# Expert phase rebuilt: transposed up-projection written straight to PSUM, per-slot w1 loads, two hT buffers, reordered tensor and vector engine turns

A Trainium2 kernel in raw Bass, reviewed for correctness before it was run.

## The reference

~~~python
import numpy as np
import jax
import jax.numpy as jnp
def _softmax(x, axis=-1):
    return jax.nn.softmax(x, axis=axis)
def _gelu(x):
    return jax.nn.gelu(x, approximate=True)
def _silu(x):
    return jax.nn.silu(x)
def _sigmoid(x):
    return jax.nn.sigmoid(x)
def _layernorm(x, axis=-1, eps=1e-05):
    m = jnp.mean(x, axis=axis, keepdims=True)
    v = jnp.var(x, axis=axis, keepdims=True)
    return (x - m) / jnp.sqrt(v + eps)
def _scatter_add(tgt, idx, src, axis=0):
    return tgt.at[idx].add(src)
def _segment_sum(src, seg, n):
    return jax.ops.segment_sum(src, seg, n)
kernel_name = 'mk_xattn_ffn_d1_seqx_r4_1bffce'
def setup_inputs(seed: int=0):
    np.random.seed(seed)
    _w = jnp.asarray
    def _rec_inputs():
        import jax
        import jax.numpy as jnp
        _rk = jax.random.key(seed)
        x = -0.0002928 + 1 * jax.random.normal(jax.random.fold_in(_rk, 1), (16, 128, 256), jnp.float32)
        _lenS = 128 - jax.random.randint(jax.random.fold_in(_rk, 7), (16,), 0, max(1, 128 // 4) + 1, jnp.int32)
        _lenS2 = 128 - jax.random.randint(jax.random.fold_in(_rk, 8), (16,), 0, max(1, 128 // 4) + 1, jnp.int32)
        _ctx_1024P = jax.random.normal(jax.random.fold_in(_rk, 11), (16, 16, 256), jnp.float32)
        _ctx_1024c = jax.random.dirichlet(jax.random.fold_in(_rk, 511), 0.3 * jnp.ones((16,), jnp.float32), (16, 128))
        _ctx_1024t = jnp.einsum('bsk,bkd->bsd', _ctx_1024c, _ctx_1024P)
        _ctx_1024t = _ctx_1024t * jax.lax.rsqrt(jnp.mean(jnp.square(_ctx_1024t)) + 1e-12) * 0.953939
        ctx_1024 = -1.39393e-06 + 0.999914 * (_ctx_1024t + 0.3 * jax.random.normal(jax.random.fold_in(_rk, 611), (16, 128, 256), jnp.float32))
        return (x, ctx_1024)
    x, ctx_1024 = _rec_inputs()
    def _L0_xattn_setup():
        import jax, jax.numpy as jnp
        import numpy as np
        HIDDEN = 256
        HEADS = 16
        HEAD_DIM = HIDDEN // HEADS
        key = jax.random.key(seed)
        ks = jax.random.split(key, 11)
        B, S = (2, 512)
        s = 1.0 / np.sqrt(HIDDEN)
        return {'query': jax.random.normal(ks[0], (B, S, HIDDEN), jnp.float32), 'key': jax.random.normal(ks[1], (B, S, HIDDEN), jnp.float32), 'value': jax.random.normal(ks[2], (B, S, HIDDEN), jnp.float32), 'Wq': jax.random.normal(ks[3], (HIDDEN, HIDDEN), jnp.float32) * s, 'bq': jnp.zeros((HIDDEN,), jnp.float32), 'Wk': jax.random.normal(ks[4], (HIDDEN, HIDDEN), jnp.float32) * s, 'bk': jnp.zeros((HIDDEN,), jnp.float32), 'Wv': jax.random.normal(ks[5], (HIDDEN, HIDDEN), jnp.float32) * s, 'bv': jnp.zeros((HIDDEN,), jnp.float32), 'Wo': jax.random.normal(ks[6], (HIDDEN, HIDDEN), jnp.float32) * s, 'bo': jnp.zeros((HIDDEN,), jnp.float32)}
    _L0_xattn_all = _L0_xattn_setup()
    _L0_xattn_in = {k: v for k, v in _L0_xattn_all.items() if k in ('Wq', 'bq', 'Wk', 'bk', 'Wv', 'bv', 'Wo', 'bo')}
    del _L0_xattn_all
    def _L0_ffn_setup():
        import jax, jax.numpy as jnp
        import numpy as np
        B, S, H, F, E = (4, 512, 256, 1024, 8)
        key = jax.random.key(seed)
        ks = jax.random.split(key, 8)
        s = 1.0 / np.sqrt(H)
        sf = 1.0 / np.sqrt(F)
        return {'x': jax.random.normal(ks[0], (B, S, H), jnp.float32), 'wr': jax.random.uniform(ks[1], (H, E), jnp.float32, -s, s), 'br': jax.random.uniform(ks[2], (E,), jnp.float32, -s, s), 'w1': jax.random.uniform(ks[3], (E, H, F), jnp.float32, -s, s), 'b1': jax.random.uniform(ks[4], (E, F), jnp.float32, -s, s), 'w2': jax.random.uniform(ks[5], (E, F, H), jnp.float32, -sf, sf), 'b2': jax.random.uniform(ks[6], (E, H), jnp.float32, -sf, sf)}
    _L0_ffn_all = _L0_ffn_setup()
    _L0_ffn_in = {k: v for k, v in _L0_ffn_all.items() if k in ('wr', 'br', 'w1', 'b1', 'w2', 'b2')}
    del _L0_ffn_all
    return {'x': x, 'ctx_1024': ctx_1024, 'L0_xattn_Wq': _L0_xattn_in['Wq'], 'L0_xattn_bq': _L0_xattn_in['bq'], 'L0_xattn_Wk': _L0_xattn_in['Wk'], 'L0_xattn_bk': _L0_xattn_in['bk'], 'L0_xattn_Wv': _L0_xattn_in['Wv'], 'L0_xattn_bv': _L0_xattn_in['bv'], 'L0_xattn_Wo': _L0_xattn_in['Wo'], 'L0_xattn_bo': _L0_xattn_in['bo'], 'L0_ffn_wr': _L0_ffn_in['wr'], 'L0_ffn_br': _L0_ffn_in['br'], 'L0_ffn_w1': _L0_ffn_in['w1'], 'L0_ffn_b1': _L0_ffn_in['b1'], 'L0_ffn_w2': _L0_ffn_in['w2'], 'L0_ffn_b2': _L0_ffn_in['b2']}
def reference(x, ctx_1024, L0_xattn_Wq, L0_xattn_bq, L0_xattn_Wk, L0_xattn_bk, L0_xattn_Wv, L0_xattn_bv, L0_xattn_Wo, L0_xattn_bo, L0_ffn_wr, L0_ffn_br, L0_ffn_w1, L0_ffn_b1, L0_ffn_w2, L0_ffn_b2):
    import jax
    import jax.numpy as jnp
    def _L0_xattn_ref(query, key, value, Wq, bq, Wk, bk, Wv, bv, Wo, bo):
        import jax, jax.numpy as jnp
        import numpy as np
        HIDDEN = 256
        HEADS = 16
        HEAD_DIM = HIDDEN // HEADS
        B, S, _ = query.shape
        Q = query @ Wq.T + bq
        K = key @ Wk.T + bk
        V = value @ Wv.T + bv
        Q = Q.reshape(B, S, HEADS, HEAD_DIM).transpose(0, 2, 1, 3)
        K = K.reshape(B, S, HEADS, HEAD_DIM).transpose(0, 2, 1, 3)
        V = V.reshape(B, S, HEADS, HEAD_DIM).transpose(0, 2, 1, 3)
        scale = jnp.sqrt(jnp.float32(HEAD_DIM))
        energy = jnp.einsum('bhqd,bhkd->bhqk', Q, K) / scale
        attn = jax.nn.softmax(energy, axis=-1)
        x = jnp.einsum('bhqk,bhkd->bhqd', attn, V)
        x = x.transpose(0, 2, 1, 3).reshape(B, S, HIDDEN)
        return x @ Wo.T + bo
    def _L0_ffn_ref(x, wr, br, w1, b1, w2, b2):
        import jax, jax.numpy as jnp
        import numpy as np
        B, S, H, F, E = (4, 512, 256, 1024, 8)
        scores = jnp.einsum('bsh,he->bse', x, wr) + br
        expert_id = jnp.argmax(scores, axis=-1)
        h = jnp.einsum('bsh,ehf->ebsf', x, w1) + b1[:, None, None, :]
        h = jax.nn.gelu(h, approximate=False)
        y = jnp.einsum('ebsf,efh->ebsh', h, w2) + b2[:, None, None, :]
        one_hot = jax.nn.one_hot(expert_id, E, dtype=x.dtype)
        out = jnp.einsum('ebsh,bse->bsh', y, one_hot)
        return out
    x = x + _L0_xattn_ref(_layernorm(x, axis=-1), ctx_1024, ctx_1024, L0_xattn_Wq, L0_xattn_bq, L0_xattn_Wk, L0_xattn_bk, L0_xattn_Wv, L0_xattn_bv, L0_xattn_Wo, L0_xattn_bo)
    x = x + _L0_ffn_ref(_layernorm(x, axis=-1), L0_ffn_wr, L0_ffn_br, L0_ffn_w1, L0_ffn_b1, L0_ffn_w2, L0_ffn_b2)
    return x
_drawn_inputs = setup_inputs
def setup_inputs(seed=0):
    import zlib
    import numpy as np
    out = dict(_drawn_inputs(seed))
    spreads = {'L0_xattn_bq': (0.0, 0.1),
     'L0_xattn_bk': (0.0, 0.8),
     'L0_xattn_bv': (0.0, 0.1),
     'L0_xattn_bo': (0.0, 0.1)}
    factors = {'L0_ffn_b1': 5.143, 'L0_ffn_b2': 3.612}
    for name, (base, spread) in spreads.items():
        noise = np.random.default_rng([zlib.crc32(name.encode()), seed]).standard_normal(out[name].shape)
        drawn = base * np.exp(spread * noise) if base else spread * noise
        out[name] = jnp.asarray(drawn.astype(out[name].dtype))
    for name, factor in factors.items():
        out[name] = (out[name] * factor).astype(out[name].dtype)
    return out
~~~

## The kernel before

This version passed the check below.

Parts that the change does not touch are left out, as marked.

~~~python
from contextlib import ExitStack
import concourse.bass as bass
from concourse import mybir
ALU = mybir.AluOpType
ACT = mybir.ActivationFunctionType
AX_X = mybir.AxisListType.X
F32 = mybir.dt.float32
F16 = mybir.dt.float16
BF16 = mybir.dt.bfloat16
I32 = mybir.dt.int32
class Batch:
    def __init__(self, half, parity):
        self.half, self.p, self.n = half, parity, half * 2 + parity
def cross_attention_moe_kernel(nc, x, ctxT, wqT, bqT, wkT, bkT, wvT, bv, woT, bo, wr, br, w1, b1T, w2, b2, out):
    NB, S, D = x.shape
    P = 128
    KC = D // P
    HEADS = 16
    HD = D // HEADS
    HG = P // HD
    QUAD = 4
    NQ = HEADS // QUAD
    E, _, F = w1.shape
    FC = F // P
    NTOK = NB * S
    TILES = NTOK // P
    SLOTS = (NTOK + E * (P - 1)) // P
    SLOTS_W = SLOTS + SLOTS % 2
    EPS = 1e-5
    SCALE = float(HD) ** -0.5
    NEWTON_STEPS = 3
    NEWTON_OPS = 3 + 3 * NEWTON_STEPS
    RSQRT_MAGIC = 0x5F3759DF
    OUT_OF_BOUNDS = 2 * NTOK
    PARTS = 3
    PRODUCTS = PARTS * (PARTS + 1) // 2
    SR = PRODUCTS * HD
    assert S == P and D == KC * P and E * TILES == P
    with ExitStack() as ctx:
        def sb(name, shape, dt=F32):
            return ctx.enter_context(nc.sbuf_tensor(name, shape, dt))
        def psum(name, shape, dt=F32):
            return ctx.enter_context(nc.psum_tensor(name, shape, dt))
        def sem(name):
            return ctx.enter_context(nc.semaphore(name))
        w1_sb = sb("w1_sb", [P, E, KC, F])
        w2_sb = sb("w2_sb", [P, E, FC, D])
        b1_sb = sb("b1_sb", [P, E * FC])
        wq_sb = sb("wq_sb", [P, KC, D])
        wk_sb = sb("wk_sb", [P, KC, D])
        wv_sb = sb("wv_sb", [P, KC, D])
        wo_sb = sb("wo_sb", [P, KC, D])
        wr_sb = sb("wr_sb", [P, KC, E])
        bq_sb = sb("bq_sb", [P, KC])
        bk_sb = sb("bk_sb", [P, KC])
        bv_sb = sb("bv_sb", [P, D])
        bo_sb = sb("bo_sb", [P, D])
        br_sb = sb("br_sb", [P, E])
        ident = sb("ident", [P, P])
        before = sb("before", [P, P], F16)
        ones = sb("ones", [P, P], F16)
# ... lines 62 to 82 left out
        probs = sb("probs", [P, HEADS, P])
        probsT = sb("probsT", [P, 2, QUAD * P])
        row_max = sb("row_max", [P, HEADS])
        neg_max = sb("neg_max", [P, HEADS])
# ... lines 87 to 110 left out
        PAD = E
# ... lines 112 to 116 left out
        slot_f = sb("slot_f", [P, SLOTS_W])
        passed, passed_n = (probsT[:, i, 0:SLOTS_W * E].rearrange("p (s e) -> p s e", e=E) for i in range(2))
        slot_e = sb("slot_e", [P, SLOTS_W])
        slot_start = sb("slot_start", [P, SLOTS_W])
        slot_e_i = sb("slot_e_i", [P, SLOTS_W], I32)
        slot_c = sb("slot_c", [P, SLOTS_W])
        slot_code = sb("slot_code", [P, SLOTS_W])
        code_hot = sb("code_hot", [P, SLOTS_W], F16)
        ids_T = sb("ids_T", [P, P], F16)
        ids = sb("ids", [P, SLOTS_W])
        ids_pad = sb("ids_pad", [P, SLOTS_W])
        gather_i = sb("gather_i", [P, SLOTS_W], I32)
        scatter_i = sb("scatter_i", [P, SLOTS_W], I32)
        g_idx = sb("g_idx", [P, 2, 1], I32)
        s_idx = sb("s_idx", [P, 2, 1], I32)
        spare = v_diag[:].rearrange("p b c h s -> p (b c h s)")
        gathered = spare[:, 0:4 * D].rearrange("p (b d) -> p b d", b=2)
        xeT = spare[:, 4 * D:6 * D].rearrange("p (b c s) -> p b c s", b=2, c=KC)
        hT = spare[:, 6 * D:6 * D + F].rearrange("p (c s) -> p c s", c=FC)
        h_sb = probsT[:].rearrange("p b k -> p (b k)")
        y_sb = record[:, 0].rearrange("p (b d) -> p b d", b=2)
        x1_b2 = record[:, 1].rearrange("p (b d) -> p b d", b=2)
        b2_sb = stacks[:].rearrange("p o h c s -> p (o h c s)").bitcast(F32)[:, 0:E * D]
        banks = [psum(f"bank{i}", [P, 512]) for i in range(8)]
        S_BANK, O_BANK, T_BANK = banks[0:3], banks[3], banks[4:6]
        Y_BANK = banks[2:4]
        BANK_A, BANK_B = banks[6], banks[7]
        records = nc.dram_tensor("records", [NTOK, 2 * D], F32).ap()
        q_turn, k_turn = (nc.dram_tensor(n, [PARTS * HD, HG * KC * P], BF16).ap() for n in ("q_turn", "k_turn"))
        names = """consts_pool consts_dve wq_in wk_in wv_in wo_in wr_in bias_in w1_in w2_in b2_in
            xb_done k_split q_split k_parted q_parted k_turned q_turned k_stacked q_stacked k_ready v_ready v_taken xT_ready xT_taken q_ready q_taken
            stats1 aggr1 stats2 aggr2 newton xn_done xn2_done scores_ready max_done neg_done exp_done
            probsT_ready probsT_taken values_weighed recip_done recip_d_done rT_ready rT_taken oT_done
            y_ready x1_done x2T_ready x2T_taken logits_ready logits_taken
            onehot_done rank_ready code_done place_hot_done codes_done code_tok_pool code_tok_dve total_ready table ids_T_ready ids_T_done
            ids_ready ids_taken index_done slots_done
            idx_copied scattered xeT_ready xeT_taken h_ready h_taken hT_ready gelu_done ye_ready ye_done
            b2_done""".split()
        sm = {n: sem(n) for n in names}
        x_in = [sem("x_in0"), sem("x_in1")]
        xb_in = [sem("xb_in0"), sem("xb_in1")]
        ctx_in = [sem("ctx_in0"), sem("ctx_in1")]
        record_out = [sem("record_out0"), sem("record_out1")]
        gathered_in = [sem("gathered_in0"), sem("gathered_in1")]
        y_out = [sem("y_out0"), sem("y_out1")]
        STACKED = 16 * PARTS
        DVE_ROWS = 10
        EARLY = range(NQ - 1)
        def held(eng, value):
            return value if isinstance(value, int) else eng.to_reg(value)
        def steps(eng, first, step, last):
            def run(b, nxt, after, prev, before):
                seq = [Batch(*v) if v is not None else None for v in (b, nxt, after, prev, before)]
                step(*seq)
            first()
            run((0, 0), (0, 1), (1, 0), None, None)
            run((0, 1), (1, 0), (1, 1), (0, 0), None)
            run((1, 0), (1, 1), (2, 0), (0, 1), (0, 0))
            with eng.Fori(1, NB // 2 - 2) as j:
                run((j, 1), (j + 1, 0), (j + 1, 1), (j, 0), (j - 1, 1))
                run((j + 1, 0), (j + 1, 1), (j + 2, 0), (j, 1), (j, 0))
# ... lines 178 to 182 left out
        def slots(eng, body):
            assert SLOTS % 2 == 1
            body(0, 0, 0)
            with eng.Fori(0, SLOTS // 2) as j:
                body(j * 2 + 1, 1, j)
                body(j * 2 + 2, 0, j + 1)
        block = ctx.enter_context(nc.Block())
        @block.sync
        def _(sp):
            def load(b):
                sp.dma_start(ctx_sb[:, b.p], ctxT[bass.ds(b.n, 1)].rearrange("o (c p) s -> p (o c) s", p=P)).then_inc(ctx_in[b.p], 16)
                sp.dma_start(x_sb[:, b.p], x[bass.ds(b.n, 1)].rearrange("o p d -> p (o d)")).then_inc(x_in[b.p], 16)
            def load_third(old):
                sp.wait_ge(sm["v_ready"], old.n + 1)
                sp.wait_ge(sm["xn_done"], old.n + 1)
                load(Batch(old.half + 1, old.p))
            def load_residual(b):
                if not (isinstance(b.n, int) and b.n < 2):
                    sp.wait_ge(sm["x1_done"], b.n - 1)
                sp.dma_start(xb_sb[:, b.p], x[bass.ds(b.n, 1)].rearrange("o p d -> p (o d)")).then_inc(xb_in[b.p], 16)
            def turn_parts(b, parts, turned, split, parted, turn, stacked):
                out = turned.rearrange("(t d) (h f) -> t h d f", t=PARTS, h=HG)
                for i in range(PARTS):
                    if i == 0:
                        first_part, before_it = held(sp, b.n + 1), held(sp, b.n * STACKED)
                        sp.wait_ge(sm[split], first_part)
                        if not (isinstance(b.n, int) and b.n == 0):
                            sp.wait_ge(sm[stacked], before_it)
                    else:
                        sp.wait_ge(sm[parted], b.n * PARTS + (i + 1))
                    sp.dma_start(out[i], parts[:, i]).then_inc(sm[turn], 16)
            def stack(b, dst, turned, turn, stacked, is_q):
                done, scored = held(sp, (b.n + 1) * STACKED), held(sp, b.n * NQ)
                sp.wait_ge(sm[turn], done)
                if not (isinstance(b.n, int) and b.n == 0):
                    sp.wait_ge(sm["scores_ready"], scored)
                row = 0
                for i in range(PARTS):
                    n = (PARTS - i) * HD
                    if is_q:
                        src = turned.rearrange("(t d) f -> t d f", t=PARTS)[i:i + 1].broadcast_to([PARTS - i, HD, HG * KC * P])
                    else:
                        src = turned[0:n]
                    sp.dma_start(dst[row:row + n].rearrange("p h c s -> p (h c s)"), src).then_inc(sm[stacked], 16)
                    row += n
            def turn(b):
# ... lines 229 to 233 left out
            def save_record(b):
                sp.wait_ge(sm["xn2_done"], b.n + 1)
                sp.dma_start(records[bass.ds(b.n * P, P), :], record[:, b.p]).then_inc(record_out[b.p], 16)
            def first():
                for b, names in ((Batch(0, 0), (("wk_in", wk_sb, wkT), ("wv_in", wv_sb, wvT), ("wq_in", wq_sb, wqT))),
                                 (Batch(0, 1), (("wo_in", wo_sb, woT),))):
                    load(b)
                    for name, dst, src in names:
                        sp.dma_start(dst[:], src.rearrange("(c p) n -> p c n", p=P)).then_inc(sm[name], 16)
                sp.dma_start(wr_sb[:], wr.rearrange("(c p) e -> p c e", p=P)).then_inc(sm["wr_in"], 16)
                turn(Batch(0, 0))
                stacks_of(Batch(0, 0))
                load_third(Batch(0, 0))
                turn(Batch(0, 1))
            def step(b, nxt, after, prev, before):
                if nxt is not None:
                    stacks_of(nxt)
                load_residual(b)
                if before is not None:
                    save_record(before)
                if not isinstance(b.n, int) or b.n + 3 < NB:
                    load_third(nxt)
                if after is not None:
                    turn(after)
            def last(prev, b):
                save_record(prev)
                save_record(b)
                sp.dma_start(b2_sb, b2.rearrange("(o n) -> o n", o=1).broadcast_to([P, E * D])).then_inc(sm["b2_in"], 16)
            steps(sp, first, step, last)
        @block.gpsimd
        def _(pool):
            g = nc.gpsimd
            g.memset(v_diag[:], 0.0)
            g.memset(ident[:], 0.0)
            g.memset(before[:], 1.0)
            g.memset(ends[:], 0.0).then_inc(sm["consts_pool"], 1)
            pool.wait_ge(sm["consts_pool"], 1)
            g.affine_select(out=ident[:], in_=ident[:], compare_op=ALU.not_equal, fill=1.0, base=0,
                            pattern=[[-1, P]], channel_multiplier=1)
            g.affine_select(out=before[:], in_=before[:], compare_op=ALU.is_ge, fill=0.0, base=-1,
                            pattern=[[1, P]], channel_multiplier=-1)
            g.memset(ones[:], 1.0)
# ... lines 276 to 279 left out
            g.iota(tok_i[:], pattern=[[P, NB]], base=1, channel_multiplier=1)
            g.iota(slot_i[:], pattern=[[1, SLOTS_W]], base=0, channel_multiplier=0).then_inc(sm["consts_pool"], 1)
            pool.wait_ge(sm["consts_pool"], 2)
            g.tensor_copy(iota_row[:], iota_i[:])
            g.tensor_copy(iota_part[:], iota_part_i[:])
            g.tensor_copy(rev[:], rev_i[:])
            g.tensor_copy(tok1[:], tok_i[:])
            g.tensor_copy(slot_f[:], slot_i[:]).then_inc(sm["consts_pool"], 1)
            def add_bo(b):
                pool.wait_ge(xb_in[b.p], (b.half + 1) * 16)
# ... lines 290 to 299 left out
            def first():
                pool.wait_ge(sm["bias_in"], 16 * 6)
                for b in (Batch(0, 0), Batch(0, 1)):
                    split(b, kT, k_parts, "k_split", "k_parted")
# ... lines 304 to 310 left out
            def scatter(s, p, j):
                if not (isinstance(j, int) and j == 0):
                    pool.wait_ge(y_out[p], j * 16)
                g.tensor_copy(s_idx[:, p], scatter_i[:, bass.ds(s, 1)]).then_inc(sm["scattered"], 1)
                count = held(pool, s + 1)
                pool.wait_ge(sm["index_done"], 2)
                pool.wait_ge(sm["scattered"], count)
                pool.wait_ge(sm["ye_done"], count)
                g.indirect_dma_start(out=out[:, :], out_offset=bass.IndirectOffsetOnAxis(ap=s_idx[:, p], axis=0),
                                     in_=y_sb[:, p], in_offset=None, bounds_check=NTOK - 1, oob_is_err=False)\
                    .then_inc(y_out[p], 16)
            def gather(s, p, wait_used=True):
                if wait_used:
                    pool.wait_ge(sm["b2_done"], s - 1)
                    pool.wait_ge(sm["xeT_taken"], s - 1)
                g.tensor_copy(g_idx[:, p], gather_i[:, bass.ds(s, 1)]).then_inc(sm["idx_copied"], 1)
                copied = held(pool, s + 1)
                pool.wait_ge(sm["index_done"], 1)
                pool.wait_ge(sm["idx_copied"], copied)
                g.indirect_dma_start(out=gathered[:, p], out_offset=None, in_=records[:, :],
                                     in_offset=bass.IndirectOffsetOnAxis(ap=g_idx[:, p], axis=0))\
                    .then_inc(gathered_in[p], 16)
            pool.wait_ge(sm["codes_done"], 1)
# ... lines 334 to 344 left out
            scatter(1, 1, 0)
            with pool.Fori(1, (SLOTS - 2) // 2) as j:
                gather(j * 2 + 2, 0)
                scatter(j * 2, 0, j)
                gather(j * 2 + 3, 1)
                scatter(j * 2 + 1, 1, j)
            done = (SLOTS - 2) // 2 * 2
            for s in range(done, SLOTS):
                if s + 2 < SLOTS:
                    gather(s + 2, s % 2)
                scatter(s, s % 2, s // 2)
            pool.wait_ge(y_out[0], 16 * ((SLOTS + 1) // 2))
            pool.wait_ge(y_out[1], 16 * (SLOTS // 2))
        @block.scalar
        def _(act):
            a = nc.scalar
            def rep(v, n):
                return v.rearrange("(o n) -> o n", o=1).broadcast_to([P, n])
            act.dma_start(bk_sb[:], bkT).then_inc(sm["bias_in"], 16)
            act.dma_start(bq_sb[:], bqT).then_inc(sm["bias_in"], 16)
            act.dma_start(bv_sb[:], rep(bv, D)).then_inc(sm["bias_in"], 16)
            act.dma_start(bo_sb[:], rep(bo, D)).then_inc(sm["bias_in"], 16)
            act.dma_start(br_sb[:], rep(br, E)).then_inc(sm["bias_in"], 16)
            act.dma_start(b1_sb[:], b1T).then_inc(sm["bias_in"], 16)
            def load_expert(b):
                e = bass.ds(b.half, 1)
                if b.p == 0:
                    act.dma_start(w1_sb[:, e].rearrange("p o c f -> p (o c) f"),
                                  w1[e].rearrange("o (c p) f -> p (o c) f", p=P)).then_inc(sm["w1_in"], 16)
                else:
                    act.dma_start(w2_sb[:, e].rearrange("p o c d -> p (o c) d"),
                                  w2[e].rearrange("o (c p) d -> p (o c) d", p=P)).then_inc(sm["w2_in"], 16)
            def exps(b, q):
                act.wait_ge(sm["neg_done"], b.n * NQ + (q + 1))
                for i in range(QUAD):
                    h = QUAD * q + i
                    ins = a.activation(probs[:, h], S_BANK[q % 3][:, P * i:P * (i + 1)], ACT.Exp, scale=SCALE,
                                       bias=neg_max[:, h:h + 1], accum_out=sums[:, b.p, h:h + 1])
                ins.then_inc(sm["exp_done"], 1)
            def take_split(b, ready, turned, split, bank, bias, whole, parts):
                act.wait_ge(sm[ready], b.n + 1)
                if not (isinstance(b.n, int) and b.n == 0):
                    act.wait_ge(sm[turned], b.n * STACKED)
                for c in range(KC):
                    a.activation(parts[:, 0, P * c:P * (c + 1)], bank[:, P * c:P * (c + 1)], ACT.Identity,
# ... lines 390 to 397 left out
            def take_xT(b):
                act.wait_ge(sm["xT_ready"], b.n + 1)
                a.copy(xnT[:], BANK_A[:, 0:D].rearrange("p (c s) -> p c s", c=KC)).then_inc(sm["xT_taken"], 1)
            def take_x2T(b):
                act.wait_ge(sm["x2T_ready"], b.n + 1)
                a.copy(x2T[:], BANK_B[:, 0:D].rearrange("p (c s) -> p c s", c=KC)).then_inc(sm["x2T_taken"], 1)
            def take_probsT(b, q):
                act.wait_ge(sm["probsT_ready"], b.n * NQ + (q + 1))
                if q >= 2:
                    act.wait_ge(sm["values_weighed"], b.n * NQ + (q - 1))
                elif not (isinstance(b.n, int) and b.n == 0):
                    act.wait_ge(sm["values_weighed"], b.n * NQ + (q - 1))
                a.copy(probsT[:, q % 2], T_BANK[q % 2][:]).then_inc(sm["probsT_taken"], 1)
            def take_rT(b):
                act.wait_ge(sm["rT_ready"], b.n + 1)
                a.copy(recipsT[:], O_BANK[:, D:2 * D].rearrange("p (c s) -> p c s", c=KC)).then_inc(sm["rT_taken"], 1)
            def first():
                act.wait_ge(sm["bias_in"], 16 * 6)
                for b in (Batch(0, 0), Batch(0, 1)):
                    take_k(b)
# ... lines 418 to 438 left out
                take_rT(b)
                if nxt is not None:
                    exps(nxt, 1)
                    exps(nxt, 2)
            def last(prev, b):
                take_x2T(prev)
                take_x2T(b)
            steps(act, first, step, last)
            with nc.scalar.register("slot_expert_act") as reg:
                def expert_gelu(s, p, j):
                    a.reg_load(reg, slot_e_i[0:1, bass.ds(s, 1)])
                    e = nc.s_assert_within(a.snap(reg), 0, E - 1)
                    for c in range(FC):
                        if c % 4 == 0:
                            act.wait_ge(sm["hT_ready"], s * 2 + (c // 4 + 1))
                        ins = a.activation(hT[:, c], T_BANK[c // 4][:, P * (c % 4):P * (c % 4 + 1)], ACT.Gelu,
                                           bias=b1_sb[:, bass.ds(e * FC + c, 1)])
                        if c % 4 == 3:
                            ins.then_inc(sm["gelu_done"], 1)
                act.wait_ge(sm["slots_done"], 1)
                slots(act, expert_gelu)
        @block.vector
        def _(dve):
            v = nc.vector
            LN2, LN1 = 0, 1
            def stats_of(src, col, name, count):
                count = held(dve, count)
                v.bn_stats(stats[:, col], src).then_inc(sm["stats" + name], 1)
                dve.wait_ge(sm["consts_dve"], 1)
                dve.wait_ge(sm["stats" + name], count)
                v.bn_aggr(mean_var[:, col], stats[:, col]).then_inc(sm["aggr" + name], 1)
            def stats_x(b):
                dve.wait_ge(x_in[b.p], (b.half + 1) * 16)
                if not isinstance(b.n, int) or b.n > 0:
                    dve.wait_ge(sm["xn_done"], b.n)
                stats_of(x_sb[:, b.p], LN1, "1", b.n + 1)
# ... lines 475 to 492 left out
            def maxima(b, q):
                dve.wait_ge(sm["scores_ready"], b.n * NQ + (q + 1))
                hs = slice(QUAD * q, QUAD * (q + 1))
                v.tensor_reduce(row_max[:, hs], S_BANK[q % 3][:].rearrange("p (h k) -> p h k", k=P), AX_X,
                                ALU.max).then_inc(sm["max_done"], 1)
                dve.wait_ge(sm["max_done"], b.n * NQ + (q + 1))
                v.tensor_scalar(neg_max[:, hs], row_max[:, hs], -SCALE, None, ALU.mult).then_inc(sm["neg_done"], 1)
            def residual(b):
                dve.wait_ge(sm["y_ready"], b.n + 1)
                dve.wait_ge(sm["xb_done"], b.n + 1)
                if not isinstance(b.n, int) or b.n >= 2:
                    dve.wait_ge(record_out[b.p], b.half * 16)
                v.tensor_tensor(record[:, b.p, 0:D], BANK_A[:, 0:D], xb_sb[:, b.p], ALU.add)\
# ... lines 506 to 531 left out
            def first():
                v.memset(mean_var[:], 1.0).then_inc(sm["consts_dve"], 1)
                dve.wait_ge(sm["consts_dve"], 1)
                b = Batch(0, 0)
                stats_x(b)
                dve.wait_ge(sm["aggr1"], 1)
                inverse_roots(0)
                normalize(xn[:], x_sb[:, 0], LN1, sm["xn_done"])
                dve.wait_ge(sm["consts_pool"], 3)
                dve.wait_ge(sm["bias_in"], 16 * 6)
                take_v(b)
                stats_x(Batch(0, 1))
# ... lines 544 to 641 left out
            link_over(v.tensor_reduce(slot_start[:], passed_n[:], AX_X, ALU.add), 8)
            v.tensor_scalar(slot_e_i[:], slot_e[:], float(E - 1), None, ALU.min).then_inc(sm["slots_done"], 1)
            link_over(v.tensor_tensor(slot_c[:], slot_f[:], slot_start[:], ALU.subtract), 9)
            link_over(v.scalar_tensor_tensor(out=slot_code[:], in0=slot_e[:], scalar=float(TILES), in1=slot_c[:],
# ... lines 646 to 653 left out
            dve.wait_ge(sm["ids_ready"], 1)
            v.tensor_copy(ids[:], BANK_A[:, 0:SLOTS_W]).then_inc(sm["ids_taken"], 1)
            dve.wait_ge(sm["ids_taken"], 1)
            v.tensor_scalar(gather_i[:], ids[:], -1.0, 0.0, ALU.add, ALU.max).then_inc(sm["index_done"], 1)
            link(v.tensor_scalar(ids_pad[:], ids[:], 0.0, float(OUT_OF_BOUNDS), ALU.is_equal, ALU.mult))
            v.scalar_tensor_tensor(out=scatter_i[:], in0=ids[:], scalar=-1.0, in1=ids_pad[:],
                                   op0=ALU.add, op1=ALU.add).then_inc(sm["index_done"], 1)
            with nc.vector.register("slot_expert_dve") as reg:
                def take_xe(s, p):
                    dve.wait_ge(sm["xeT_ready"], s + 1)
                    v.tensor_copy(xeT[:, p], BANK_A[:, 0:D].rearrange("p (c s) -> p c s", c=KC))\
                        .then_inc(sm["xeT_taken"], 1)
                def take_h(s):
                    for c in range(2):
                        dve.wait_ge(sm["h_ready"], s * 2 + (c + 1))
                        v.tensor_copy(h_sb[:, 512 * c:512 * (c + 1)], S_BANK[c][:]).then_inc(sm["h_taken"], 1)
                def add_b2(s, p, j):
                    v.reg_load(reg, slot_e_i[0:1, bass.ds(s, 1)])
                    e = nc.s_assert_within(v.snap(reg), 0, E - 1)
                    dve.wait_ge(gathered_in[p], (j + 1) * 16)
                    v.tensor_tensor(x1_b2[:, p], gathered[:, p, 0:D], b2_sb[:, bass.ds(e * D, D)], ALU.add)\
                        .then_inc(sm["b2_done"], 1)
                def finish(s, p, j):
                    dve.wait_ge(sm["b2_done"], s + 1)
                    dve.wait_ge(sm["ye_ready"], s + 1)
                    if not (isinstance(j, int) and j == 0):
                        dve.wait_ge(y_out[p], j * 16)
                    v.tensor_tensor(y_sb[:, p], x1_b2[:, p], Y_BANK[p][:, 0:D], ALU.add)\
                        .then_inc(sm["ye_done"], 1)
                def turn(s, p, j, more=True):
                    take_h(s + 1)
                    finish(s, p, j)
                    if more:
                        take_xe(s + 2, p)
                        dve.wait_ge(sm["ye_done"], s + 1)
                        add_b2(s + 2, p, j + 1)
                dve.wait_ge(sm["b2_in"], 16)
                for s in range(2):
                    take_xe(s, s)
                    add_b2(s, s, 0)
                take_h(0)
                turn(0, 0, 0)
                turn(1, 1, 0)
                with dve.Fori(1, SLOTS // 2 - 1) as j:
                    turn(j * 2, 0, j)
                    turn(j * 2 + 1, 1, j)
                j = SLOTS // 2 - 1
                turn(j * 2, 0, j)
                turn(j * 2 + 1, 1, j, False)
                finish(SLOTS - 1, 0, j + 1)
        @block.tensor
        def _(pe):
            t = nc.tensor
# ... lines 707 to 717 left out
            def turn_x(b):
                pe.wait_ge(sm["xn_done"], b.n + 1)
                for c in range(KC):
                    ins = t.transpose(BANK_A[:, P * c:P * (c + 1)], xn[:, P * c:P * (c + 1)], ident[:])
                ins.then_inc(sm["xT_ready"], 1)
            def project_q(b):
# ... lines 724 to 729 left out
            def scores(b, qs):
# ... lines 731 to 733 left out
                for q in qs:
                    if q == NQ - 1:
                        pe.wait_ge(sm["exp_done"], b.n * NQ + 1)
                    elif q == 0 and not (isinstance(b.n, int) and b.n == 0):
                        pe.wait_ge(sm["exp_done"], b.n * NQ)
                    for i in range(QUAD):
                        c, h = divmod(q * QUAD + i, HG)
                        ins = t.matmul(S_BANK[q % 3][:, P * i:P * (i + 1)], q_stack[0:SR, h, c], k_stack[0:SR, h, c],
                                       start=True, stop=True)
                    ins.then_inc(sm["scores_ready"], 1)
# ... lines 744 to 778 left out
            def first():
                b = Batch(0, 0)
                pe.wait_ge(sm["wk_in"], 16)
                project_k(b)
                pe.wait_ge(sm["consts_pool"], 3)
                turn_x(b)
                pe.wait_ge(sm["wv_in"], 16)
                pe.wait_ge(sm["k_split"], 1)
                project_v(b)
                pe.wait_ge(sm["wq_in"], 16)
                project_q(b)
                nxt = Batch(0, 1)
# ... lines 791 to 795 left out
                scores(b, range(NQ))
                pe.wait_ge(sm["wo_in"], 16)
                pe.wait_ge(sm["wr_in"], 16)
            def step(b, nxt, after, prev, before):
                start = b.n if isinstance(b.n, int) else NB
# ... lines 801 to 834 left out
                if before is not None:
                    if after is not None:
                        pe.wait_ge(sm["k_split"], after.n + 1)
                    elif nxt is not None:
                        pe.wait_ge(sm["v_taken"], nxt.n + 1)
                    else:
                        pe.wait_ge(sm["x2T_taken"], b.n - 2)
                    turn_x2(before)
# ... lines 843 to 846 left out
                if before is not None:
                    if after is not None:
                        pe.wait_ge(sm["q_split"], after.n + 1)
                    else:
                        pe.wait_ge(sm["x1_done"], b.n)
                    route(before)
# ... lines 853 to 872 left out
            ins.then_inc(sm["rank_ready"], 1)
            for b in range(NB):
                if b < DVE_ROWS:
                    pe.wait_ge(sm["code_tok_dve"], b + 1)
                else:
                    pe.wait_ge(sm["code_tok_pool"], b + 1 - DVE_ROWS)
                pe.wait_ge(sm["place_hot_done"], b + 1)
                ins = t.matmul(BANK_B[:, 0:P], code_tok[:, b], place_hot[:, b], start=(b == 0), stop=(b == NB - 1))
            ins.then_inc(sm["ids_T_ready"], 1)
            pe.wait_ge(sm["ids_T_done"], 1)
            pe.wait_ge(sm["code_done"], 1)
            t.matmul(BANK_A[:, 0:SLOTS_W], ids_T[:], code_hot[:], start=True, stop=True).then_inc(sm["ids_ready"], 1)
            pe.wait_ge(sm["w1_in"], 16 * E)
            pe.wait_ge(sm["w2_in"], 16 * E)
            pe.wait_ge(sm["ids_taken"], 1)
            pe.wait_ge(sm["slots_done"], 1)
            def turn_xe(s, p, j):
                pe.wait_ge(gathered_in[p], (j + 1) * 16)
                if not (isinstance(s, int) and s == 0):
                    pe.wait_ge(sm["xeT_taken"], s)
                for c in range(KC):
                    ins = t.transpose(BANK_A[:, P * c:P * (c + 1)], gathered[:, p, D + P * c:D + P * (c + 1)], ident[:])
                ins.then_inc(sm["xeT_ready"], 1)
            def up(s, p, e):
                pe.wait_ge(sm["xeT_taken"], s + 1)
                for n in range(2):
                    for c in range(KC):
                        ins = t.matmul(S_BANK[n][:], xeT[:, p, c],
                                       w1_flat[:, bass.ds(e * (KC * F) + (c * F + 512 * n), 512)],
                                       start=(c == 0), stop=(c == KC - 1))
                    ins.then_inc(sm["h_ready"], 1)
            def turn_h(s):
                for c in range(FC):
                    if c % 4 == 0:
                        pe.wait_ge(sm["h_taken"], s * 2 + (c // 4 + 1))
                    ins = t.transpose(T_BANK[c // 4][:, P * (c % 4):P * (c % 4 + 1)], h_sb[:, P * c:P * (c + 1)],
                                      ident[:])
                    if c % 4 == 3:
                        ins.then_inc(sm["hT_ready"], 1)
            def down(s, p, e):
                for c in range(FC):
                    if c % 4 == 0:
                        pe.wait_ge(sm["gelu_done"], s * 2 + (c // 4 + 1))
                    ins = t.matmul(Y_BANK[p][:, 0:D], hT[:, c],
                                   w2_flat[:, bass.ds(e * (FC * D) + c * D, D)],
                                   start=(c == 0), stop=(c == FC - 1))
                ins.then_inc(sm["ye_ready"], 1)
            w1_flat = w1_sb[:].rearrange("p e c f -> p (e c f)")
            w2_flat = w2_sb[:].rearrange("p e c d -> p (e c d)")
            with nc.tensor.register("slot_expert_0") as reg0, nc.tensor.register("slot_expert_1") as reg1:
                def expert_of(reg, s):
                    t.reg_load(reg, slot_e_i[0:1, bass.ds(s, 1)])
                    return nc.s_assert_within(t.snap(reg), 0, E - 1)
                turn_xe(0, 0, 0)
                turn_xe(1, 1, 0)
                up(0, 0, expert_of(reg0, 0))
                turn_h(0)
                assert SLOTS % 2 == 1
                with pe.Fori(0, SLOTS // 2 - 1) as j:
                    s = j * 2
                    up(s + 1, 1, expert_of(reg1, s + 1))
                    down(s, 0, expert_of(reg0, s))
                    turn_xe(s + 2, 0, j + 1)
                    turn_h(s + 1)
                    up(s + 2, 0, expert_of(reg0, s + 2))
                    down(s + 1, 1, expert_of(reg1, s + 1))
                    turn_xe(s + 3, 1, j + 1)
                    turn_h(s + 2)
                s = SLOTS - 3
                up(s + 1, 1, expert_of(reg1, s + 1))
                down(s, 0, expert_of(reg0, s))
                turn_xe(s + 2, 0, s // 2 + 1)
                turn_h(s + 1)
                up(s + 2, 0, expert_of(reg0, s + 2))
                down(s + 1, 1, expert_of(reg1, s + 1))
                turn_h(s + 2)
                down(s + 2, 0, expert_of(reg0, s + 2))
def kernel(x, ctx_1024, L0_xattn_Wq, L0_xattn_bq, L0_xattn_Wk, L0_xattn_bk, L0_xattn_Wv, L0_xattn_bv, L0_xattn_Wo,
           L0_xattn_bo, L0_ffn_wr, L0_ffn_br, L0_ffn_w1, L0_ffn_b1, L0_ffn_w2, L0_ffn_b2):
    import numpy as np
    import concourse.bacc as bacc
    from concourse.bass_utils import run_bass_kernel_spmd as run
    x = np.asarray(x)
    E, F = np.asarray(L0_ffn_b1).shape
    arrays = {
        "x": x,
        "ctxT": np.asarray(ctx_1024).transpose(0, 2, 1),
        "wqT": np.asarray(L0_xattn_Wq).T, "bqT": np.asarray(L0_xattn_bq).reshape(-1, 128).T,
# ... lines 961 to 963 left out
        "wr": L0_ffn_wr, "br": L0_ffn_br,
        "w1": L0_ffn_w1, "b1T": np.asarray(L0_ffn_b1).reshape(E * F // 128, 128).T,
        "w2": L0_ffn_w2, "b2": np.asarray(L0_ffn_b2).reshape(-1),
    }
    arrays = {k: np.ascontiguousarray(v) for k, v in arrays.items()}
    nc = bacc.Bacc("TRN2", target_bir_lowering=False, num_devices=1)
    args = [nc.dram_tensor(f"in_{k}", v.shape, F32, kind="ExternalInput").ap() for k, v in arrays.items()]
    out = nc.dram_tensor("out", [x.shape[0] * x.shape[1], x.shape[2]], F32, kind="ExternalOutput").ap()
# ... lines 972 to 975 left out
~~~

## The change

The expert phase now computes the hidden layer already transposed, with w1 chunks stationary and `xeT` moving. The copies through `h_sb` and the PE transposes of `turn_h` therefore disappear, and Gelu reads the product directly from PSUM. Two pairs of banks (`H_BANK`) and two `hT` buffers let `up` of the next slot run beside Gelu and `down` of the current one. The resident 64 KiB-per-partition w1 is replaced by a two-slot buffer that the sync queue fills with each slot's expert. `take_xe` and `turn_xe` move earlier so that the next slot's input is ready sooner.

~~~diff
--- before.py
+++ after.py
@@ -42,9 +42,9 @@
         def psum(name, shape, dt=F32):
             return ctx.enter_context(nc.psum_tensor(name, shape, dt))
         def sem(name):
             return ctx.enter_context(nc.semaphore(name))
-        w1_sb = sb("w1_sb", [P, E, KC, F])
+        w1_slot = sb("w1_slot", [P, 2, KC, F])
         w2_sb = sb("w2_sb", [P, E, FC, D])
         b1_sb = sb("b1_sb", [P, E * FC])
         wq_sb = sb("wq_sb", [P, KC, D])
         wk_sb = sb("wk_sb", [P, KC, D])
@@ -131,33 +131,34 @@
         s_idx = sb("s_idx", [P, 2, 1], I32)
         spare = v_diag[:].rearrange("p b c h s -> p (b c h s)")
         gathered = spare[:, 0:4 * D].rearrange("p (b d) -> p b d", b=2)
         xeT = spare[:, 4 * D:6 * D].rearrange("p (b c s) -> p b c s", b=2, c=KC)
-        hT = spare[:, 6 * D:6 * D + F].rearrange("p (c s) -> p c s", c=FC)
-        h_sb = probsT[:].rearrange("p b k -> p (b k)")
+        hT = spare[:, 6 * D:6 * D + 2 * F].rearrange("p (b c s) -> p b c s", b=2, c=FC)
         y_sb = record[:, 0].rearrange("p (b d) -> p b d", b=2)
         x1_b2 = record[:, 1].rearrange("p (b d) -> p b d", b=2)
         b2_sb = stacks[:].rearrange("p o h c s -> p (o h c s)").bitcast(F32)[:, 0:E * D]
         banks = [psum(f"bank{i}", [P, 512]) for i in range(8)]
         S_BANK, O_BANK, T_BANK = banks[0:3], banks[3], banks[4:6]
         Y_BANK = banks[2:4]
+        H_BANK = (banks[0:2], banks[4:6])
         BANK_A, BANK_B = banks[6], banks[7]
         records = nc.dram_tensor("records", [NTOK, 2 * D], F32).ap()
         q_turn, k_turn = (nc.dram_tensor(n, [PARTS * HD, HG * KC * P], BF16).ap() for n in ("q_turn", "k_turn"))
-        names = """consts_pool consts_dve wq_in wk_in wv_in wo_in wr_in bias_in w1_in w2_in b2_in
+        names = """consts_pool consts_dve wq_in wk_in wv_in wo_in wr_in bias_in w2_in b2_in
             xb_done k_split q_split k_parted q_parted k_turned q_turned k_stacked q_stacked k_ready v_ready v_taken xT_ready xT_taken q_ready q_taken
             stats1 aggr1 stats2 aggr2 newton xn_done xn2_done scores_ready max_done neg_done exp_done
             probsT_ready probsT_taken values_weighed recip_done recip_d_done rT_ready rT_taken oT_done
             y_ready x1_done x2T_ready x2T_taken logits_ready logits_taken
             onehot_done rank_ready code_done place_hot_done codes_done code_tok_pool code_tok_dve total_ready table ids_T_ready ids_T_done
             ids_ready ids_taken index_done slots_done
-            idx_copied scattered xeT_ready xeT_taken h_ready h_taken hT_ready gelu_done ye_ready ye_done
+            idx_copied scattered xeT_ready xeT_taken hT_ready gelu_done ye_ready ye_done
             b2_done""".split()
         sm = {n: sem(n) for n in names}
         x_in = [sem("x_in0"), sem("x_in1")]
         xb_in = [sem("xb_in0"), sem("xb_in1")]
         ctx_in = [sem("ctx_in0"), sem("ctx_in1")]
         record_out = [sem("record_out0"), sem("record_out1")]
+        w1_in = [sem("w1_in0"), sem("w1_in1")]
         gathered_in = [sem("gathered_in0"), sem("gathered_in1")]
         y_out = [sem("y_out0"), sem("y_out1")]
         STACKED = 16 * PARTS
         DVE_ROWS = 10
@@ -259,8 +260,23 @@
                 save_record(prev)
                 save_record(b)
                 sp.dma_start(b2_sb, b2.rearrange("(o n) -> o n", o=1).broadcast_to([P, E * D])).then_inc(sm["b2_in"], 16)
             steps(sp, first, step, last)
+            with nc.sync.register("slot_expert_sp") as reg:
+                def load_up_weights(s, p, j):
+                    sp.reg_load(reg, slot_e_i[0:1, bass.ds(s, 1)])
+                    e = nc.s_assert_within(sp.snap(reg), 0, E - 1)
+                    if not (isinstance(j, int) and j == 0):
+                        sp.wait_ge(sm["hT_ready"], (s - 1) * 2)
+                    sp.dma_start(w1_slot[:, p], w1[bass.ds(e, 1)].rearrange("o (c p) f -> p (o c) f", p=P))\
+                        .then_inc(w1_in[p], 16)
+                sp.wait_ge(sm["slots_done"], 1)
+                load_up_weights(0, 0, 0)
+                load_up_weights(1, 1, 0)
+                with sp.Fori(1, SLOTS // 2) as j:
+                    load_up_weights(j * 2, 0, j)
+                    load_up_weights(j * 2 + 1, 1, j)
+                load_up_weights(SLOTS - 1, 0, SLOTS // 2)
         @block.gpsimd
         def _(pool):
             g = nc.gpsimd
             g.memset(v_diag[:], 0.0)
@@ -367,12 +383,9 @@
             act.dma_start(br_sb[:], rep(br, E)).then_inc(sm["bias_in"], 16)
             act.dma_start(b1_sb[:], b1T).then_inc(sm["bias_in"], 16)
             def load_expert(b):
                 e = bass.ds(b.half, 1)
-                if b.p == 0:
-                    act.dma_start(w1_sb[:, e].rearrange("p o c f -> p (o c) f"),
-                                  w1[e].rearrange("o (c p) f -> p (o c) f", p=P)).then_inc(sm["w1_in"], 16)
-                else:
+                if b.p == 1:
                     act.dma_start(w2_sb[:, e].rearrange("p o c d -> p (o c) d"),
                                   w2[e].rearrange("o (c p) d -> p (o c) d", p=P)).then_inc(sm["w2_in"], 16)
             def exps(b, q):
                 act.wait_ge(sm["neg_done"], b.n * NQ + (q + 1))
@@ -447,12 +460,14 @@
             with nc.scalar.register("slot_expert_act") as reg:
                 def expert_gelu(s, p, j):
                     a.reg_load(reg, slot_e_i[0:1, bass.ds(s, 1)])
                     e = nc.s_assert_within(a.snap(reg), 0, E - 1)
+                    if not (isinstance(s, int) and s < 2):
+                        act.wait_ge(sm["ye_ready"], s - 1)
                     for c in range(FC):
                         if c % 4 == 0:
                             act.wait_ge(sm["hT_ready"], s * 2 + (c // 4 + 1))
-                        ins = a.activation(hT[:, c], T_BANK[c // 4][:, P * (c % 4):P * (c % 4 + 1)], ACT.Gelu,
+                        ins = a.activation(hT[:, p, c], H_BANK[p][c // 4][:, P * (c % 4):P * (c % 4 + 1)], ACT.Gelu,
                                            bias=b1_sb[:, bass.ds(e * FC + c, 1)])
                         if c % 4 == 3:
                             ins.then_inc(sm["gelu_done"], 1)
                 act.wait_ge(sm["slots_done"], 1)
@@ -662,12 +677,8 @@
                 def take_xe(s, p):
                     dve.wait_ge(sm["xeT_ready"], s + 1)
                     v.tensor_copy(xeT[:, p], BANK_A[:, 0:D].rearrange("p (c s) -> p c s", c=KC))\
                         .then_inc(sm["xeT_taken"], 1)
-                def take_h(s):
-                    for c in range(2):
-                        dve.wait_ge(sm["h_ready"], s * 2 + (c + 1))
-                        v.tensor_copy(h_sb[:, 512 * c:512 * (c + 1)], S_BANK[c][:]).then_inc(sm["h_taken"], 1)
                 def add_b2(s, p, j):
                     v.reg_load(reg, slot_e_i[0:1, bass.ds(s, 1)])
                     e = nc.s_assert_within(v.snap(reg), 0, E - 1)
                     dve.wait_ge(gathered_in[p], (j + 1) * 16)
@@ -680,19 +691,18 @@
                         dve.wait_ge(y_out[p], j * 16)
                     v.tensor_tensor(y_sb[:, p], x1_b2[:, p], Y_BANK[p][:, 0:D], ALU.add)\
                         .then_inc(sm["ye_done"], 1)
                 def turn(s, p, j, more=True):
-                    take_h(s + 1)
+                    if more:
+                        take_xe(s + 2, p)
                     finish(s, p, j)
                     if more:
-                        take_xe(s + 2, p)
                         dve.wait_ge(sm["ye_done"], s + 1)
                         add_b2(s + 2, p, j + 1)
                 dve.wait_ge(sm["b2_in"], 16)
                 for s in range(2):
                     take_xe(s, s)
                     add_b2(s, s, 0)
-                take_h(0)
                 turn(0, 0, 0)
                 turn(1, 1, 0)
                 with dve.Fori(1, SLOTS // 2 - 1) as j:
                     turn(j * 2, 0, j)
@@ -881,9 +891,8 @@
             ins.then_inc(sm["ids_T_ready"], 1)
             pe.wait_ge(sm["ids_T_done"], 1)
             pe.wait_ge(sm["code_done"], 1)
             t.matmul(BANK_A[:, 0:SLOTS_W], ids_T[:], code_hot[:], start=True, stop=True).then_inc(sm["ids_ready"], 1)
-            pe.wait_ge(sm["w1_in"], 16 * E)
             pe.wait_ge(sm["w2_in"], 16 * E)
             pe.wait_ge(sm["ids_taken"], 1)
             pe.wait_ge(sm["slots_done"], 1)
             def turn_xe(s, p, j):
@@ -892,61 +901,51 @@
                     pe.wait_ge(sm["xeT_taken"], s)
                 for c in range(KC):
                     ins = t.transpose(BANK_A[:, P * c:P * (c + 1)], gathered[:, p, D + P * c:D + P * (c + 1)], ident[:])
                 ins.then_inc(sm["xeT_ready"], 1)
-            def up(s, p, e):
+            def up(s, p, j):
+                pe.wait_ge(w1_in[p], (j + 1) * 16)
                 pe.wait_ge(sm["xeT_taken"], s + 1)
-                for n in range(2):
+                if not (isinstance(s, int) and s < 2):
+                    pe.wait_ge(sm["gelu_done"], (s - 1) * 2)
+                for f in range(FC):
                     for c in range(KC):
-                        ins = t.matmul(S_BANK[n][:], xeT[:, p, c],
-                                       w1_flat[:, bass.ds(e * (KC * F) + (c * F + 512 * n), 512)],
+                        ins = t.matmul(H_BANK[p][f // 4][:, P * (f % 4):P * (f % 4 + 1)],
+                                       w1_slot[:, p, c, P * f:P * (f + 1)], xeT[:, p, c],
                                        start=(c == 0), stop=(c == KC - 1))
-                    ins.then_inc(sm["h_ready"], 1)
-            def turn_h(s):
-                for c in range(FC):
-                    if c % 4 == 0:
-                        pe.wait_ge(sm["h_taken"], s * 2 + (c // 4 + 1))
-                    ins = t.transpose(T_BANK[c // 4][:, P * (c % 4):P * (c % 4 + 1)], h_sb[:, P * c:P * (c + 1)],
-                                      ident[:])
-                    if c % 4 == 3:
+                    if f % 4 == 3:
                         ins.then_inc(sm["hT_ready"], 1)
             def down(s, p, e):
                 for c in range(FC):
                     if c % 4 == 0:
                         pe.wait_ge(sm["gelu_done"], s * 2 + (c // 4 + 1))
-                    ins = t.matmul(Y_BANK[p][:, 0:D], hT[:, c],
+                    ins = t.matmul(Y_BANK[p][:, 0:D], hT[:, p, c],
                                    w2_flat[:, bass.ds(e * (FC * D) + c * D, D)],
                                    start=(c == 0), stop=(c == FC - 1))
                 ins.then_inc(sm["ye_ready"], 1)
-            w1_flat = w1_sb[:].rearrange("p e c f -> p (e c f)")
             w2_flat = w2_sb[:].rearrange("p e c d -> p (e c d)")
             with nc.tensor.register("slot_expert_0") as reg0, nc.tensor.register("slot_expert_1") as reg1:
                 def expert_of(reg, s):
                     t.reg_load(reg, slot_e_i[0:1, bass.ds(s, 1)])
                     return nc.s_assert_within(t.snap(reg), 0, E - 1)
                 turn_xe(0, 0, 0)
                 turn_xe(1, 1, 0)
-                up(0, 0, expert_of(reg0, 0))
-                turn_h(0)
+                up(0, 0, 0)
                 assert SLOTS % 2 == 1
                 with pe.Fori(0, SLOTS // 2 - 1) as j:
                     s = j * 2
-                    up(s + 1, 1, expert_of(reg1, s + 1))
+                    up(s + 1, 1, j)
+                    turn_xe(s + 2, 0, j + 1)
                     down(s, 0, expert_of(reg0, s))
-                    turn_xe(s + 2, 0, j + 1)
-                    turn_h(s + 1)
-                    up(s + 2, 0, expert_of(reg0, s + 2))
+                    up(s + 2, 0, j + 1)
+                    turn_xe(s + 3, 1, j + 1)
                     down(s + 1, 1, expert_of(reg1, s + 1))
-                    turn_xe(s + 3, 1, j + 1)
-                    turn_h(s + 2)
                 s = SLOTS - 3
-                up(s + 1, 1, expert_of(reg1, s + 1))
+                up(s + 1, 1, s // 2)
+                turn_xe(s + 2, 0, s // 2 + 1)
                 down(s, 0, expert_of(reg0, s))
-                turn_xe(s + 2, 0, s // 2 + 1)
-                turn_h(s + 1)
-                up(s + 2, 0, expert_of(reg0, s + 2))
+                up(s + 2, 0, s // 2 + 1)
                 down(s + 1, 1, expert_of(reg1, s + 1))
-                turn_h(s + 2)
                 down(s + 2, 0, expert_of(reg0, s + 2))
 def kernel(x, ctx_1024, L0_xattn_Wq, L0_xattn_bq, L0_xattn_Wk, L0_xattn_bk, L0_xattn_Wv, L0_xattn_bv, L0_xattn_Wo,
            L0_xattn_bo, L0_ffn_wr, L0_ffn_br, L0_ffn_w1, L0_ffn_b1, L0_ffn_w2, L0_ffn_b2):
     import numpy as np
~~~

## The check

The check is the build for the chip, then a run in the instruction-level simulator with its race detector on. The run must end, and the outputs must be finite and agree with the reference within bounds. The ways it can end:

A. it passes
B. a data race: two accesses to the same memory (SBUF, PSUM or DRAM) that nothing orders, a PSUM bank conflict among them
C. a semaphore race: a wait that different increments can meet, or an increment or clear that is not ordered with a wait and can change what the wait sees
D. deadlock or hang: instructions wait on each other for ever, whether the build finds the cycle, the simulator stops, or the run times out
E. NaN or inf turns up in an output or on the way
F. wrong values: finite, but they differ from the reference by more than the check allows
G. a read of memory that was never written or still holds another tile's data, or an access out of bounds
H. the build refuses the kernel: no space, an operand or instruction that the hardware rules do not allow, or a check of the builder such as low-precision accumulation
I. the chip stops the program with an error

## The review, before the run

Sizes: SLOTS = 3064 // 128 = 23, so slots 0 to 22 run, 12 on parity 0 and 11 on parity 1.

**w1_slot.** SP fills it and PE reads it.
- Reuse waits `hT_ready >= (s - 1) * 2`, which is exactly the end of `up(s-2)`.
- `up` waits `w1_in[p] >= (j + 1) * 16`. The loop and tail arguments give 12*16 for slot 22 and 11*16 for slot 21, matching the loads.
- Load s+2 cannot issue before `up(s)` has consumed load s. Two DMAs are never in flight on one semaphore.
- `slot_e_i` is read after `slots_done`.

**H_BANK.** PE writes it and ACT reads it.
- `up(s)` waits `gelu_done >= (s - 1) * 2`, the end of Gelu s-2.
- Inside a slot, ACT reads the first bank while PE writes the second.
- Groups within a bank run one after another, so each `start=(c == 0)` clears only the bits of closed groups. The Trainium skill's PSUM page says that the data stays.
- Banks 4 and 5 were last read by ACT in attention, and PE has already waited for those copies.

**hT.** ACT waits `ye_ready >= s - 1`, so `down(s-2)` has finished reading that half. `spare` is now used up to column 3584. The old layout needed 2560, which implies two v_diag parities of 2048 each, 4096 in all.

**Layout and numerics.** `w1_slot` chunk [d, f] stationary times `xeT` [d, s] gives [f, s]. The per-partition bias `e * FC + c` still fits. It is fp32 throughout.

**xeT and gathered.** `take_xe(s+2)` waits for `turn_xe(s+2)`, which PE issues after `up(s+1)`, hence after `up(s)`. `gather` still waits on `b2_done` and `xeT_taken`.

**Deadlock.** `turn_xe(s+2)` needs `gather(s+2)`. That needs `add_b2(s)`, which follows `finish(s-2)` and `down(s-2)`, both earlier. In the visible Pool loop, gather precedes scatter, so moving `take_xe` before `finish` closes no cycle.

**Y_BANK: least trust.** PE's `down(s)` writes `Y_BANK[p]`, and DVE's `finish(s-2)` reads it. `down` has no direct wait on `ye_done`.

In the old code the order was indirect. DVE ran `finish(s)` and then `take_xe(s + 2, p)`, and `up(s+2)` waited `xeT_taken >= s + 3`. So `down(s+2)` followed `finish(s)`.

The new `turn` runs `take_xe(s + 2, p)` before `finish(s, p, j)`. That signal no longer covers the read.

In steady state another edge replaces it. Before `down(k)`, PE runs `up(k+1)`, which waits for `take_xe(k+1)`. DVE runs that in turn(k-1), after all of turn(k-2), including its `ye_done` wait. This covers k up to 21.

In the tail there is no `up(23)`. PE runs `up(22)`, `down(21)`, `down(22)`.
- `up(22)` waits `xeT_taken >= 23`, signalled by `take_xe(22)` at the head of turn(20), before `finish(20)`.
- `down(21)` and `down(22)` wait only on `gelu_done`. Gelu 22 depends only on `hT_ready` and on `ye_ready >= 21`, both signalled by PE.
- `gather(22)` depends on `add_b2(20)`, hence on `finish(18)`, which is too early.
- After `finish(20)`, DVE signals `ye_done` 21 and `b2_done` 23. Neither reaches PE before `down(22)`.

So `down(22)` writes bank 2 with no order against DVE's read of bank 2 in `finish(20)`. `finish(20)` will normally be long over, because `up(22)` and `down(21)` lie between, so the values would probably be right. A race detector that follows semaphores must still report the pair. On the chip, the same PSUM page says that access by two engines to one bank and quadrant at the same time is a collision, not something the hardware arbitrates. A PE wait on `ye_done >= 21` before the last `down` would restore the order.

Chances: A 11%, B 80%, C 2%, D 2%, E 0.5%, F 1%, G 1%, H 2%, I 0.5%.
Forecast: B.

## The result

The version failed with a data race.

~~~text
PsumBankConflict: PSUM bank conflict (core 0): PE WRITE(bank2) and the earlier DVE READ(bank2) both use PSUM bank 2, partitions 0-31, and nothing orders them: the earlier instruction is DVE instruction #690 and engine PE is only synchronized with DVE instructions through #689. Two engines may not access one 2048-byte PSUM bank within the same 32-partition quadrant at the same time, reads included and whether or not their bytes overlap (here partitions 0-127 on DVE and 0-127 on PE): the bank is one single-ported RAM per partition and the hardware does not arbitrate. On trn2 the NEFF runs to completion and NRT reports TRAINIUM_NC_ERROR_TYPE_PSUM_COLLISION (NRT_EXEC_COMPLETED_WITH_ERR, code 1004), a colliding read can return corrupted data and a colliding Activation or DVE write is mostly dropped; measured for every pairing of a PE write, an Activation read or write and a DVE read or write in one block, clean across quadrants and across banks. Order the two with a semaphore wait, or put them on different banks. (neuron-cc's scheduler fences such pairs, in a pass concourse does not run; Tile serializes the accesses to each PSUM bank.)
Prior Instruction I-2600 : DVE TensorTensor wait:S[y_out0]>=160 out=[dt.float32@record_set:[[1024, 128], [1, 256]]] in=[dt.float32@record_set+512:[[1024, 128], [1, 256]], dt.float32@bank2_set:[[512, 128], [1, 256]]] op=AluOpType.add  update:S[ye_done]++1
Current Instruction I-4021 :  PE Matmult out=[dt.float32@bank2_set:[[512, 128], [1, 256]]] in=[dt.float32@w2_sb_set:R[PE_tmp_4019][[16384, 128], [1, 256]], dt.float32@v_diag_set+1536:[[4096, 128], [1, 128]]] start_tensor_calc=True stop_tensor_calc=False tile_size=(128, 128) tile_position=(0, 0) 
~~~

## The repair

A later version passed the same check. Against the failing version:

~~~diff
--- before.py
+++ after.py
@@ -909,35 +909,43 @@
                     pe.wait_ge(sm["gelu_done"], (s - 1) * 2)
                 for f in range(FC):
                     for c in range(KC):
                         ins = t.matmul(H_BANK[p][f // 4][:, P * (f % 4):P * (f % 4 + 1)],
                                        w1_slot[:, p, c, P * f:P * (f + 1)], xeT[:, p, c],
                                        start=(c == 0), stop=(c == KC - 1))
                     if f % 4 == 3:
                         ins.then_inc(sm["hT_ready"], 1)
             def down(s, p, e):
+                if not (isinstance(s, int) and s < 2):
+                    pe.wait_ge(sm["ye_done"], s - 1)
                 for c in range(FC):
                     if c % 4 == 0:
                         pe.wait_ge(sm["gelu_done"], s * 2 + (c // 4 + 1))
                     ins = t.matmul(Y_BANK[p][:, 0:D], hT[:, p, c],
                                    w2_flat[:, bass.ds(e * (FC * D) + c * D, D)],
                                    start=(c == 0), stop=(c == FC - 1))
                 ins.then_inc(sm["ye_ready"], 1)
             w2_flat = w2_sb[:].rearrange("p e c d -> p (e c d)")
             with nc.tensor.register("slot_expert_0") as reg0, nc.tensor.register("slot_expert_1") as reg1:
                 def expert_of(reg, s):
                     t.reg_load(reg, slot_e_i[0:1, bass.ds(s, 1)])
                     return nc.s_assert_within(t.snap(reg), 0, E - 1)
                 turn_xe(0, 0, 0)
                 turn_xe(1, 1, 0)
                 up(0, 0, 0)
                 assert SLOTS % 2 == 1
-                with pe.Fori(0, SLOTS // 2 - 1) as j:
+                up(1, 1, 0)
+                turn_xe(2, 0, 1)
+                down(0, 0, expert_of(reg0, 0))
+                up(2, 0, 1)
+                turn_xe(3, 1, 1)
+                down(1, 1, expert_of(reg1, 1))
+                with pe.Fori(1, SLOTS // 2 - 1) as j:
                     s = j * 2
                     up(s + 1, 1, j)
                     turn_xe(s + 2, 0, j + 1)
                     down(s, 0, expert_of(reg0, s))
                     up(s + 2, 0, j + 1)
                     turn_xe(s + 3, 1, j + 1)
                     down(s + 1, 1, expert_of(reg1, s + 1))
                 s = SLOTS - 3
                 up(s + 1, 1, s // 2)
~~~

## Which parts matter

Each of these was run through the same check:

- only the part of the repair at lines 934 to 934 (from `with pe.Fori(0, SLOTS // 2 - 1) as j:`) of the failing version: failed with a data race, as before

## Why

The fault is in the PSUM banks named by `Y_BANK = banks[2:4]`. `down(s)` on PE writes `Y_BANK[p]`, and `finish(s)` on DVE reads it. Two slots later, `down(s + 2)` writes the same bank. Nothing in the new `down` waits for DVE: its only wait is on `gelu_done`.

The old version had no direct wait there either, but two other edges covered the read. DVE ran `take_h(s + 1)`, then `finish(s)`, then `take_xe(s + 2)`. `up(s + 2)` waited for `take_xe(s + 2)`, which came after `finish(s)`. `turn_h(s + 2)` waited for `take_h(s + 2)`, which ran in the next `turn` and so also came after `finish(s)`.

The change removed `take_h` and moved `take_xe(s + 2, p)` in front of `finish(s, p, j)`. Both edges were lost.

Through most of the run a substitute exists. Before `down(k)`, PE runs `up(k + 1)`, which waits for `take_xe(k + 1)`. DVE issues that at the head of turn k-1, after `finish(k - 2)`. With SLOTS = 23 the last slot is 22, and no `up(23)` exists.

The tail on PE is `up(22)`, `down(21)`, `down(22)`. `up(22)` needs `xeT_taken` to reach 23, which `take_xe(22)` signals just before `finish(20)`. `down(22)` needs only Gelu of slot 22, which follows from PE's own signals.

The message matches. The DVE instruction waits on `S[y_out0]>=160`, and `finish` waits `j * 16`, so j = 10 and s = 20. The PE instruction is the first matmul of a group into bank 2. Its operand at `v_diag_set+1536` is column 6 * D, the first chunk of `hT[:, 0]`. On parity 0 after `finish(20)` that is `down(22)`. PE is synchronised through DVE instruction #689 and the read is #690. This fits `take_xe(22)` being the compute instruction just before `finish(20)`.

The repair adds this to `down`:

`pe.wait_ge(sm["ye_done"], s - 1)`

For s = 22 the value is 21, which is the increment of `finish(20)`. The semaphore is raised by the reading instruction itself, so the wait cures the fault and does not merely silence the check. It closes no cycle: `finish(s - 2)` needs `down(s - 2)` and `take_xe(s)`, for which PE issues `down(s - 2)` and `turn_xe(s)` before `down(s)`, and in the printed Pool loop the DMAs behind them wait for nothing later than `finish(s - 3)`.

The other part peels the first loop trip and starts the loop at `pe.Fori(1, SLOTS // 2 - 1)`. Run alone, it failed with a data race as before, so it does not order the pair. It serves the new wait: inside the loop s is not a Python int, so from j = 0 the wait would ask for -1 at slot 0. The added wait without the peeling was not run, so whether such a value is accepted is not settled.

A smaller repair would be a single PE wait for `ye_done` to reach 21 before the last `down` (not run).

## On a chip

It could do harm: the Trainium skill's page on PSUM says that two engines on one bank and quadrant at once raise `PSUM_COLLISION` with possibly wrong read data, and by the code a `finish(20)` held back past `down(22)` would read the sums of slot 22. In most runs `finish(20)` would probably be over, because `up(22)` and `down(21)` lie between, but no run on a chip is shown.

## The review in hindsight

The review forecast B and named the exact pair, `down(22)` against `finish(20)` on bank 2. The deciding step was following the substitute edge to its end: "In the tail there is no `up(23)`." Checking only the steady state would have passed the kernel. The repair it proposed, a wait on `ye_done >= 21` before the last `down`, is the value the later version uses for that slot.

Two details were incomplete. It described one old edge, through `take_xe`, and missed the second: `turn_h(s + 2)` waited on `h_taken`, whose copies came after `finish(s)`. The loss therefore needs both the removal of `take_h` and the move of `take_xe`.

It also traced `gather(22)` through `add_b2(20)` to `finish(18)`, which is right, but left out a later edge: Pool runs `scatter(19)` first, which waits for `finish(19)`. That still falls short of `finish(20)`, so the verdict stands.

## What to carry to other kernels

When a change removes a copy or moves an instruction ahead of another on the same engine, list which accesses its semaphore was covering by program order, and find a new edge for each. Follow a substitute edge to the last trip of the pipeline, because an edge that comes from the next slot's work is absent when there is no next slot. For a PSUM bank that is used again, a direct wait on its reader's own semaphore makes the order easy to check; check that the wait's value also makes sense in the first loop trips.
